# Hand-synchronised two-group cross-attention with LayerNorm: split float32r matmuls, a fixed fill schedule and per-engine loops over the batch

A Trainium2 kernel in raw Bass, reviewed for correctness before it was run.

## The reference

~~~python
import numpy as np
import jax
import jax.numpy as jnp
def _softmax(x, axis=-1):
    return jax.nn.softmax(x, axis=axis)
def _gelu(x):
    return jax.nn.gelu(x, approximate=True)
def _silu(x):
    return jax.nn.silu(x)
def _sigmoid(x):
    return jax.nn.sigmoid(x)
def _layernorm(x, axis=-1, eps=1e-05):
    m = jnp.mean(x, axis=axis, keepdims=True)
    v = jnp.var(x, axis=axis, keepdims=True)
    return (x - m) / jnp.sqrt(v + eps)
def _scatter_add(tgt, idx, src, axis=0):
    return tgt.at[idx].add(src)
def _segment_sum(src, seg, n):
    return jax.ops.segment_sum(src, seg, n)
kernel_name = 'mk_xattn_seq_d1_seqx_r2_822750'
def setup_inputs(seed: int=0):
    np.random.seed(seed)
    _w = jnp.asarray
    def _rec_inputs():
        import jax
        import jax.numpy as jnp
        _rk = jax.random.key(seed)
        x = -0.0002928 + 1 * jax.random.normal(jax.random.fold_in(_rk, 1), (16, 512, 512), jnp.float32)
        _lenS = 512 - jax.random.randint(jax.random.fold_in(_rk, 7), (16,), 0, max(1, 512 // 4) + 1, jnp.int32)
        _lenS2 = 512 - jax.random.randint(jax.random.fold_in(_rk, 8), (16,), 0, max(1, 512 // 4) + 1, jnp.int32)
        _ctx_1024P = jax.random.normal(jax.random.fold_in(_rk, 11), (16, 16, 512), jnp.float32)
        _ctx_1024c = jax.random.dirichlet(jax.random.fold_in(_rk, 511), 0.3 * jnp.ones((16,), jnp.float32), (16, 512))
        _ctx_1024t = jnp.einsum('bsk,bkd->bsd', _ctx_1024c, _ctx_1024P)
        _ctx_1024t = _ctx_1024t * jax.lax.rsqrt(jnp.mean(jnp.square(_ctx_1024t)) + 1e-12) * 0.953939
        ctx_1024 = -1.39393e-06 + 0.999914 * (_ctx_1024t + 0.3 * jax.random.normal(jax.random.fold_in(_rk, 611), (16, 512, 512), jnp.float32))
        _validS = jnp.arange(512)[None, :] < _lenS[:, None]
        _validS2 = jnp.arange(512)[None, :] < _lenS2[:, None]
        _causal = jnp.tril(jnp.ones((512, 512), dtype=bool))
        mask_Bx1xSxS2_fk1 = jnp.where(jnp.broadcast_to(_validS2[:, None, None, :], (16, 1, 512, 512)), 1.0, 0.0).astype(jnp.float32)
        return (x, ctx_1024, mask_Bx1xSxS2_fk1)
    x, ctx_1024, mask_Bx1xSxS2_fk1 = _rec_inputs()
    def _L0_xattn_setup():
        import jax, jax.numpy as jnp
        import numpy as np
        B, S, D = (2, 1024, 512)
        H, DH = (16, 64)
        LN_EPS = 1e-05
        key = jax.random.key(seed)
        ks = jax.random.split(key, 12)
        scale = 1.0 / np.sqrt(D)
        inp = {'q': jax.random.normal(ks[0], (B, S, D), jnp.float32), 'k': jax.random.normal(ks[1], (B, S, D), jnp.float32), 'v': jax.random.normal(ks[2], (B, S, D), jnp.float32), 'mask': (jax.random.uniform(ks[3], (B, 1, S, S)) < 0.9).astype(jnp.float32), 'Wq': jax.random.normal(ks[4], (D, H * DH), jnp.float32) * scale, 'bq': jnp.zeros((H * DH,), jnp.float32), 'Wk': jax.random.normal(ks[5], (D, H * DH), jnp.float32) * scale, 'bk': jnp.zeros((H * DH,), jnp.float32), 'Wv': jax.random.normal(ks[6], (D, H * DH), jnp.float32) * scale, 'bv': jnp.zeros((H * DH,), jnp.float32), 'Wo': jax.random.normal(ks[7], (H * DH, D), jnp.float32) * scale, 'bo': jnp.zeros((D,), jnp.float32), 'gamma': jnp.ones((D,), jnp.float32), 'beta': jnp.zeros((D,), jnp.float32)}
        return inp
    _L0_xattn_all = _L0_xattn_setup()
    _L0_xattn_in = {k: v for k, v in _L0_xattn_all.items() if k in ('Wq', 'bq', 'Wk', 'bk', 'Wv', 'bv', 'Wo', 'bo', 'gamma', 'beta')}
    del _L0_xattn_all
    return {'x': x, 'ctx_1024': ctx_1024, 'mask_Bx1xSxS2_fk1': mask_Bx1xSxS2_fk1, 'L0_xattn_Wq': _L0_xattn_in['Wq'], 'L0_xattn_bq': _L0_xattn_in['bq'], 'L0_xattn_Wk': _L0_xattn_in['Wk'], 'L0_xattn_bk': _L0_xattn_in['bk'], 'L0_xattn_Wv': _L0_xattn_in['Wv'], 'L0_xattn_bv': _L0_xattn_in['bv'], 'L0_xattn_Wo': _L0_xattn_in['Wo'], 'L0_xattn_bo': _L0_xattn_in['bo'], 'L0_xattn_gamma': _L0_xattn_in['gamma'], 'L0_xattn_beta': _L0_xattn_in['beta']}
def reference(x, ctx_1024, mask_Bx1xSxS2_fk1, L0_xattn_Wq, L0_xattn_bq, L0_xattn_Wk, L0_xattn_bk, L0_xattn_Wv, L0_xattn_bv, L0_xattn_Wo, L0_xattn_bo, L0_xattn_gamma, L0_xattn_beta):
    import jax
    import jax.numpy as jnp
    def _L0_xattn_ref(q, k, v, mask, Wq, bq, Wk, bk, Wv, bv, Wo, bo, gamma, beta):
        import jax, jax.numpy as jnp
        import numpy as np
        B, S, D = (2, 1024, 512)
        H, DH = (16, 64)
        LN_EPS = 1e-05
        b, s, _ = q.shape
        Q = (q @ Wq + bq).reshape(b, s, H, DH).transpose(0, 2, 1, 3)
        K = (k @ Wk + bk).reshape(b, s, H, DH).transpose(0, 2, 1, 3)
        V = (v @ Wv + bv).reshape(b, s, H, DH).transpose(0, 2, 1, 3)
        scores = jnp.einsum('bhqd,bhkd->bhqk', Q, K) / jnp.sqrt(jnp.float32(DH))
        scores = scores * mask
        attn = jax.nn.softmax(scores, axis=-1)
        ctx = jnp.einsum('bhqk,bhkd->bhqd', attn, V)
        ctx = ctx.transpose(0, 2, 1, 3).reshape(b, s, H * DH)
        out = ctx @ Wo + bo
        x = q + out
        mu = jnp.mean(x, axis=-1, keepdims=True)
        var = jnp.var(x, axis=-1, keepdims=True)
        return (x - mu) * jax.lax.rsqrt(var + LN_EPS) * gamma + beta
    x = _L0_xattn_ref(x, ctx_1024, ctx_1024, mask_Bx1xSxS2_fk1, L0_xattn_Wq, L0_xattn_bq, L0_xattn_Wk, L0_xattn_bk, L0_xattn_Wv, L0_xattn_bv, L0_xattn_Wo, L0_xattn_bo, L0_xattn_gamma, L0_xattn_beta)
    return x
_drawn_inputs = setup_inputs
def setup_inputs(seed=0):
    import zlib
    import numpy as np
    out = dict(_drawn_inputs(seed))
    spreads = {'L0_xattn_bq': (0.0, 0.35),
     'L0_xattn_bk': (0.0, 2.0),
     'L0_xattn_bv': (0.0, 0.1),
     'L0_xattn_bo': (0.0, 0.1),
     'L0_xattn_gamma': (1.0, 0.2),
     'L0_xattn_beta': (0.0, 0.1)}
    factors = {}
    for name, (base, spread) in spreads.items():
        noise = np.random.default_rng([zlib.crc32(name.encode()), seed]).standard_normal(out[name].shape)
        drawn = base * np.exp(spread * noise) if base else spread * noise
        out[name] = jnp.asarray(drawn.astype(out[name].dtype))
    for name, factor in factors.items():
        out[name] = (out[name] * factor).astype(out[name].dtype)
    return out
~~~

## The kernel

A first version; none has passed the check yet.

The kernel computes masked cross-attention, output projection, residual and LayerNorm in raw Bass, eight heads at a time, passing the first group's sum through a DRAM tensor `partial`. Each matmul operand is split into a float32r high part and a remainder, so a few fast products recover near-fp32 accuracy. A static `FILL_SCHEDULE` places projections, input transposes and output products between the attention steps of each head. Every hand-over uses a monotonic semaphore whose expected value is computed from the batch, head and tile index.

~~~python
from contextlib import ExitStack
import concourse.bass as bass
from concourse import mybir
F32 = mybir.dt.float32
F32R = mybir.dt.float32r
ALU = mybir.AluOpType
ACT = mybir.ActivationFunctionType
P = 128
B, S, D = 16, 512, 512
H, DH = 16, 64
GROUPS = 2
GH = H // GROUPS
GW = GH * DH
PAIRS = GH // 2
QT, KT, DT = S // P, S // P, D // P
SCORE_SCALE = 1.0 / 8.0
LN_EPS = 1e-05
RAW_SLOTS = 4
NX = QT + KT
NSTAGED = NX + KT
DMA = 16
SCORE_BANKS, PT_BANKS, FREE_STAGES = 2, 2, 2
CTX_BANKS = 1
FILL_SCHEDULE = [
    (0, 0, "K", 1), (0, 2, "Q", 1), (0, 4, "B", 0), (0, 5, "B", 1), (0, 6, "B", 2), (0, 7, "B", 3),
    (1, 2, "K", 2), (1, 5, "Q", 2),
    (2, 5, "K", 3), (3, 2, "Q", 3),
    (3, 4, "X", 0), (3, 5, "X", 1), (3, 6, "X", 2), (3, 7, "X", 3),
    (4, 0, "X", 4), (4, 1, "X", 5), (4, 2, "X", 6), (4, 3, "X", 7),
    (4, 6, "K", 0),
    (5, 0, "A", 0), (5, 2, "A", 1), (5, 4, "A", 2), (5, 5, "A", 3),
    (6, 2, "Q", 0),
    (7, 4, "V", 0), (7, 5, "V", 1), (7, 6, "V", 2), (7, 7, "V", 3),
]
FILL_BANKS = 3
FILL_BANK = {(kind, k): n % FILL_BANKS for n, (_, _, kind, k) in enumerate(FILL_SCHEDULE)}
def fills(slot, step, first, last):
    for s, t, kind, k in FILL_SCHEDULE:
        if (s, t) != (slot, step):
            continue
        ahead = kind in "XV" or (kind in "KQ" and k == 0)
        if (kind == "B" and first) or (ahead and last):
            continue
        yield kind, k
def fill_step(kind, k):
    return next((s, t) for s, t, kd, i in FILL_SCHEDULE if (kd, i) == (kind, k))
def cross_attention(nc, x, c, mask, wq, bq, wk, bk, wv, bv, wo, bo, gamma, beta, out):
    ctx = ExitStack()
    with ctx:
        def sb(name, shape, dt=F32):
            return ctx.enter_context(nc.sbuf_tensor(name, shape, dt))
        def ps(name, shape):
            return ctx.enter_context(nc.psum_tensor(name, shape, F32))
        def sem(name):
            return ctx.enter_context(nc.semaphore(name))
        partial = nc.dram_tensor("partial", (B, S, D), F32, kind="Internal").ap()
        w_hi = {w: sb(f"w{w}_hi", [P, DT, GW], F32R) for w in "qkv"}
        w_lo = {w: sb(f"w{w}_lo", [P, DT, GW], F32R) for w in "qkv"}
        w_hi["o"] = sb("wo_hi", [P, PAIRS, D], F32R)
        w_lo["o"] = sb("wo_lo", [P, PAIRS, D], F32R)
        xT = {t: (sb(f"{t}T_hi", [P, DT, S], F32R), sb(f"{t}T_lo", [P, DT, S], F32R)) for t in "cx"}
        q_stack = sb("q_stack", [P, 2, 2, S], F32R)
        k_twice = sb("k_twice", [P, 2, 2, 2, S], F32R)
        v_sb = sb("v_sb", [P, KT, 2 * GW], F32R)
        mask_sb = sb("mask_sb", [P, QT, S])
        acc = sb("acc", [P, QT, D])
        raw = sb("raw", [P, RAW_SLOTS, D])
        stage = sb("stage", [P, 2, S])
        probs = sb("probs", [P, 2, QT, S])
        pT_hi = sb("pT_hi", [P, KT, S], F32R)
        pT_lo = sb("pT_lo", [P, KT, S], F32R)
        ctxT_hi = sb("ctxT_hi", [P, 2, S], F32R)
        ctxT_lo = sb("ctxT_lo", [P, 2, S], F32R)
        crossed = sb("crossed", [P, S])
        ctxT = sb("ctxT", [P, S])
        gamma_b, beta_b, bo_b = sb("gamma_b", [P, D]), sb("beta_b", [P, D]), sb("bo_b", [P, D])
        ident = sb("ident", [P, P])
        bias_col = {n: sb(f"b{n}_col", [P, GROUPS * PAIRS]) for n in "qkv"}
        row_max, neg_max = sb("row_max", [P, 2, QT]), sb("neg_max", [P, 2, QT])
        row_sum, inv_sum = sb("row_sum", [P, 2, QT]), sb("inv_sum", [P, 2, QT])
        stats, moments = sb("stats", [P, QT, 6]), sb("moments", [P, QT, 2])
        eps4, half4 = sb("eps4", [P, QT]), sb("half4", [P, QT])
        var_eps, rstd = sb("var_eps", [P, QT]), sb("rstd", [P, QT])
        score_ps = ps("score_ps", [P, SCORE_BANKS, S])
        pT_ps = ps("pT_ps", [P, PT_BANKS, S])
        ctx_ps = ps("ctx_ps", [P, S])
        fill_ps = ps("fill_ps", [P, FILL_BANKS, S])
        consts_in = sem("consts_in")
        consts_set = sem("consts_set")
        w_in = {w: sem(f"w_in_{w}") for w in "qkvo"}
        w_hi_done = sem("w_hi_done")
        w_split = sem("w_split")
        raw_in = [sem(f"raw_in{r}") for r in range(RAW_SLOTS)]
        mask_in = [sem(f"mask_in{q}") for q in range(QT)]
        acc_in = [sem(f"acc_in{q}") for q in range(QT)]
        stored = [sem(f"stored{q}") for q in range(QT)]
        x_ready = sem("x_ready")
        v_ready = sem("v_ready")
        staged = sem("staged")
        stage_hi = sem("stage_hi")
        stage_split = sem("stage_split")
        qk_ready = sem("qk_ready")
        qk_hi = sem("qk_hi")
        qk_lo = sem("qk_lo")
        k_dup = [[sem(f"k_dup{i}{a}") for a in "ab"] for i in range(2)]
        s_ready = sem("s_ready")
        masked = sem("masked")
        max_negated = sem("max_negated")
        exp_done = sem("exp_done")
        sum_inverted = sem("sum_inverted")
        p_ready = sem("p_ready")
        t_ready = sem("t_ready")
        pT_hi_done = sem("pT_hi_done")
        pT_split = sem("pT_split")
        pv_ready = sem("pv_ready")
        ctx_crossed = sem("ctx_crossed")
        ctx_added = sem("ctx_added")
        ctx_hi_done = sem("ctx_hi_done")
        ctx_split = sem("ctx_split")
        out_ready = sem("out_ready")
        acc_added = sem("acc_added")
        bo_added = sem("bo_added")
        stats_done = sem("stats_done")
        moments_done = sem("moments_done")
        eps_added = sem("eps_added")
        rstd_done = sem("rstd_done")
        centered = sem("centered")
        normed = sem("normed")
        waits_passed = sem("waits_passed")
        def staged_no(n, kind, k):
            return n * NSTAGED + (k if kind == "X" else NX + k) + 1
        def qk_no(n, kind, p):
            return n * 2 * PAIRS + 2 * p + (kind == "Q") + 1
        def out_no(n, kind, q):
            return n * 2 * QT + (q if kind == "A" else QT + q) + 1
        def fill_read(n, kind, k):
            if kind in "XV":
                return staged, staged_no(n, kind, k)
            if kind in "KQ":
                return qk_lo, qk_no(n, kind, k)
            return acc_added, out_no(n, kind, k)
        def batch_of(it, slot, kind, k):
            if kind == "B":
                return it - 1
            return it + 1 if kind in "XV" or (kind in "KQ" and k == 0) else it
        def batches(eng, prologue, body, epilogue):
            for g in range(GROUPS):
                prologue(g)
                body(g, 0, True, False)
                with eng.Fori(1, B - 1) as b:
                    body(g, b, False, False)
                body(g, B - 1, False, True)
                epilogue(g)
        def wait_alone(eng, semaphore, value):
            eng.wait_ge(semaphore, value)
            if not isinstance(value, int):
                eng.sem_inc(waits_passed, 1)
        def head_at(it, slot, last):
            if slot + 1 < GH:
                return it, slot + 1
            return (None, None) if last else (it + 1, 0)
        def v_part(tile, lo):
            view = v_sb[:, tile, :].rearrange("p (j a e) -> p j a e", a=4, e=DH)
            return view[:, :, 1:3, :] if lo else view[:, :, 0:4:3, :]
        block = ctx.enter_context(nc.Block())
        @block.sync
        def _(sp):
            for n, vec in (("q", bq), ("k", bk), ("v", bv)):
                with nc.allow_non_contiguous_dma(reason="once, 1024 values to columns"):
                    sp.dma_start(bias_col[n][:, :], vec.rearrange("(j p) -> p j", p=P)).then_inc(consts_in, DMA)
            for dst, vec in ((gamma_b, gamma), (beta_b, beta), (bo_b, bo)):
                sp.dma_start(dst[:, :], vec.partition_broadcast(P)).then_inc(consts_in, DMA)
            def load_raw(n, b, j):
                if isinstance(n, int) and n * NX + j < RAW_SLOTS:
                    pass
                else:
                    sp.wait_ge(x_ready, n * NX + j - RAW_SLOTS + 1)
                src, t = (c, j) if j < KT else (x, j - KT)
                sp.dma_start(raw[:, j % RAW_SLOTS, :], src[b, t * P:(t + 1) * P, :]).then_inc(
                    raw_in[j % RAW_SLOTS], DMA)
            def load_mask(n, b, q):
                if not (isinstance(n, int) and n == 0):
                    sp.wait_ge(masked, (n * GH - 1) * QT + q + 1 + SCORE_BANKS)
                sp.dma_start(mask_sb[:, q, :], mask[b, 0, q * P:(q + 1) * P, :]).then_inc(mask_in[q], DMA)
            def load_acc(g, it, b, q, first):
                if not (isinstance(it, int) and it == 0):
                    sp.wait_ge(stored[q], it * DMA)
                src = (x, partial)[g]
                sp.dma_start(acc[:, q, :], src[b, q * P:(q + 1) * P, :]).then_inc(acc_in[q], DMA)
            def store(g, it, b, q):
                if g == 0:
                    sp.wait_ge(acc_added, out_no(it, "B", q))
                else:
                    sp.wait_ge(normed, (it - B) * QT + q + 1)
                dst = (partial, out)[g]
                sp.dma_start(dst[b, q * P:(q + 1) * P, :], acc[:, q, :]).then_inc(stored[q], DMA)
            def prologue(g):
                if g:
                    sp.wait_ge(out_ready, out_no(g * B - 1, "B", QT - 1))
                cols = slice(g * GW, (g + 1) * GW)
                for i, (w, mat) in enumerate((("q", wq), ("k", wk), ("v", wv), ("o", wo))):
                    if i >= 2:
                        sp.wait_ge(w_split, 4 * g + i - 1)
                    src = mat[cols, :].rearrange("(j p) n -> p j n", p=P) if w == "o" else \
                        mat[:, cols].rearrange("(j p) n -> p j n", p=P)
                    sp.dma_start(probs[:, i % 2, :, :], src).then_inc(w_in[w], DMA)
                    if i < 2:
                        for j in range(4 * i, 4 * i + 4):
                            if i == 0:
                                load_raw(g * B, 0, j)
                for j in range(RAW_SLOTS, NX):
                    load_raw(g * B, 0, j)
                for q in range(QT):
                    load_mask(g * B, 0, q)
            def body(g, b, first, last):
                it = b + g * B
                if not last:
                    for j in range(RAW_SLOTS):
                        load_raw(it + 1, b + 1, j)
                for q in range(QT):
                    if not first:
                        store(g, it - 1, b - 1, q)
                for q in range(QT):
                    load_acc(g, it, b, q, first)
                if not last:
                    for j in range(RAW_SLOTS, NX):
                        load_raw(it + 1, b + 1, j)
                    for q in range(QT):
                        load_mask(it + 1, b + 1, q)
            def epilogue(g):
                for q in range(QT):
                    store(g, g * B + B - 1, B - 1, q)
            batches(sp, prologue, body, epilogue)
            for q in range(QT):
                sp.wait_ge(stored[q], GROUPS * B * DMA)
        @block.tensor
        def _(pe):
            def three_products(bank, lhs, rhs, tiles, more=None):
                todo = [(a, r, t) for t in tiles for a, r in ((0, 0), (1, 0), (0, 1))]
                for n, (a, r, t) in enumerate(todo):
                    mm = nc.tensor.matmul(bank, lhs(a, t), rhs(r, t), start=(n == 0), stop=(n == len(todo) - 1))
                return mm
            def fill(n, kind, k, free):
                if free is not None:
                    pe.wait_ge(*free)
                bank = fill_ps[:, FILL_BANK[kind, k], :]
                if kind == "X":
                    pe.wait_ge(raw_in[k % RAW_SLOTS], (n * (NX // RAW_SLOTS) + k // RAW_SLOTS + 1) * DMA)
                    for t in range(DT):
                        mm = nc.tensor.transpose(bank[:, t * P:(t + 1) * P], raw[:, k % RAW_SLOTS, t * P:(t + 1) * P],
                                                 ident[:, :])
                    mm.then_inc(x_ready, 1)
                elif kind in "KQ":
                    if k == 0:
                        pe.wait_ge(stage_split, staged_no(n, "X", NX - 1 if kind == "Q" else KT - 1) + FREE_STAGES)
                    w = kind.lower()
                    act = xT["x" if kind == "Q" else "c"]
                    three_products(bank, lambda a, t: (w_hi, w_lo)[a][w][:, t, k * P:(k + 1) * P],
                                   lambda r, t: act[r][:, t, :], range(DT)).then_inc(qk_ready, 1)
                elif kind == "V":
                    three_products(bank, lambda a, t: xT["c"][a][:, t, k * P:(k + 1) * P],
                                   lambda r, t: (w_hi, w_lo)[r]["v"][:, t, :], range(DT)).then_inc(v_ready, 1)
                else:
                    pair0 = 0 if kind == "A" else 2
                    if k == 0:
                        pe.wait_ge(ctx_split, n * PAIRS + pair0 + 2)
                    three_products(bank, lambda a, t: (ctxT_hi, ctxT_lo)[a][:, t % 2, k * P:(k + 1) * P],
                                   lambda r, t: (w_hi, w_lo)[r]["o"][:, t, :], (pair0, pair0 + 1)).then_inc(out_ready, 1)
            def scores(n, h, q):
                par, ab = (h // 2) % 2, h % 2
                if q == 0:
                    pe.wait_ge(qk_lo, qk_no(n, "Q", h // 2))
                    pe.wait_ge(k_dup[par][ab], (n * 2 + h // 4 + 1) * DMA)
                pe.wait_ge(masked, (n * GH + h) * QT + q + 1)
                bank = score_ps[:, q % SCORE_BANKS, :]
                qs = q_stack[:, par, ab, q * P:(q + 1) * P]
                nc.tensor.matmul(bank, qs, k_twice[:, par, ab, 0, :], start=True, stop=False)
                nc.tensor.matmul(bank, qs, k_twice[:, par, ab, 1, :], start=False, stop=True).then_inc(s_ready, 1)
            def transposes(it, h, t):
                if t == 0:
                    pe.wait_ge(p_ready, (it * GH + h + 1) * QT)
                pe.wait_ge(pT_split, (it * GH + h) * KT + t + 1)
                for q in range(QT):
                    mm = nc.tensor.transpose(pT_ps[:, t % PT_BANKS, q * P:(q + 1) * P],
                                             probs[:, h % 2, q, t * P:(t + 1) * P], ident[:, :])
                mm.then_inc(t_ready, 1)
            def values(it, h, t):
                if h == 0 and t == 0:
                    pe.wait_ge(stage_split, staged_no(it, "V", KT - 1) + FREE_STAGES)
                if t == 0:
                    pe.wait_ge(ctx_added, it * GH + h + 1)
                pe.wait_ge(pT_split, (it * GH + h) * KT + t + 1 + PT_BANKS)
                v = v_sb[:, t, h * P:(h + 1) * P]
                nc.tensor.matmul(ctx_ps[:, :], v, pT_hi[:, t, :], start=(t == 0), stop=False)
                mm = nc.tensor.matmul(ctx_ps[:, :], v, pT_lo[:, t, :], start=False, stop=(t == KT - 1))
                if t == KT - 1:
                    mm.then_inc(pv_ready, 1)
            def prologue(g):
                n = g * B
                if g == 0:
                    pe.wait_ge(consts_set, 4)
                users = {}
                for kind, k in [("X", j) for j in range(NX)] + [("K", 0), ("Q", 0)] + [("V", t) for t in range(KT)]:
                    bank = FILL_BANK[kind, k]
                    free = users.get(bank)
                    if free is None and g:
                        free = (acc_added, out_no(n - 1, "B", QT - 1))
                    if kind == "K":
                        pe.wait_ge(w_split, 4 * g + 4)
                    fill(n, kind, k, free)
                    users[bank] = fill_read(n, kind, k)
                for q in range(QT):
                    if n == 0 and q < SCORE_BANKS:
                        pe.wait_ge(masked, q + 1)
                    scores(n, 0, q)
            def body(g, b, first, last):
                it = b + g * B
                users = {FILL_BANK["V", t]: fill_read(it, "V", t) for t in range(KT)}
                for slot in range(GH):
                    for step in range(8):
                        if step < 4:
                            transposes(it, slot, step)
                            n, h = head_at(it, slot, last)
                            if n is not None:
                                scores(n, h, step)
                        else:
                            values(it, slot, step - 4)
                        for kind, k in fills(slot, step, first, last):
                            n = batch_of(it, slot, kind, k)
                            bank = FILL_BANK[kind, k]
                            fill(n, kind, k, users[bank])
                            users[bank] = fill_read(n, kind, k)
            def epilogue(g):
                it = g * B + B - 1
                users = {FILL_BANK["A", q]: fill_read(it, "A", q) for q in range(QT)}
                for q in range(QT):
                    bank = FILL_BANK["B", q]
                    fill(it, "B", q, users[bank])
                    users[bank] = fill_read(it, "B", q)
            batches(pe, prologue, body, epilogue)
        @block.scalar
        def _(act):
            def evacuate(n, kind, k):
                bank = fill_ps[:, FILL_BANK[kind, k], :]
                if kind in "XV":
                    i = staged_no(n, kind, k)
                    act.wait_ge(*((x_ready, n * NX + k + 1) if kind == "X" else (v_ready, n * KT + k + 1)))
                    act.wait_ge(stage_split, i)
                    slot = (k if kind == "X" else NX + k) % 2
                    nc.scalar.activation(stage[:, slot, :], bank, ACT.Copy).then_inc(staged, 1)
                elif kind in "KQ":
                    act.wait_ge(qk_ready, qk_no(n, kind, k))
                    for ab, part in ((0, slice(0, DH)), (1, slice(DH, P))):
                        dst = k_twice[part, k % 2, ab, 0, :] if kind == "K" else q_stack[part, k % 2, ab, :]
                        last = nc.scalar.activation(dst, bank[part, :], ACT.Identity,
                                                    bias=bias_of(kind, n, k)[part, :])
                    last.then_inc(qk_hi, 1)
            group = [0]
            def bias_of(kind, n, k):
                col = group[0] * PAIRS + k
                return bias_col[kind.lower()][:, col:col + 1]
            def duplicate_keys(n, p):
                act.wait_ge(qk_lo, qk_no(n, "K", p))
                for ab, (a, z) in ((0, (slice(0, DH), slice(DH, P))), (1, (slice(DH, P), slice(0, DH)))):
                    act.dma_start(k_twice[z, p % 2, ab, :, :].bitcast(F32),
                                  k_twice[a, p % 2, ab, :, :].bitcast(F32)).then_inc(k_dup[p % 2][ab], DMA)
            def exponentials(n, h, half):
                act.wait_ge(max_negated, (n * GH + h) * 2 + half + 1)
                for q in (2 * half, 2 * half + 1):
                    nc.scalar.activation(probs[:, h % 2, q, :], probs[:, h % 2, q, :], ACT.Exp,
                                         bias=neg_max[:, h % 2, q:q + 1],
                                         accum_out=row_sum[:, h % 2, q:q + 1]).then_inc(exp_done, 1)
            def transposed_hi(it, h, t):
                act.wait_ge(t_ready, (it * GH + h) * KT + t + 1)
                nc.scalar.activation(pT_hi[:, t, :], pT_ps[:, t % PT_BANKS, :], ACT.Copy).then_inc(pT_hi_done, 1)
            def cross(it, h):
                act.wait_ge(pv_ready, it * GH + h + 1)
                dst, src = (slice(0, DH), slice(DH, P)) if h % 2 == 0 else (slice(DH, P), slice(0, DH))
                nc.scalar.activation(crossed[dst, :], ctx_ps[src, :], ACT.Copy).then_inc(ctx_crossed, 1)
            def prologue(g):
                group[0] = g
                if g == 0:
                    act.wait_ge(consts_in, 6 * DMA)
                n = g * B
                for i, w in enumerate("qkvo"):
                    act.wait_ge(w_in[w], (g + 1) * DMA)
                    nc.scalar.activation(w_hi[w][:, :, :], probs[:, i % 2, :, :], ACT.Copy).then_inc(w_hi_done, 1)
                for j in range(NX):
                    evacuate(n, "X", j)
                evacuate(n, "K", 0)
                duplicate_keys(n, 0)
                evacuate(n, "Q", 0)
                for t in range(KT):
                    evacuate(n, "V", t)
                exponentials(n, 0, 0)
                exponentials(n, 0, 1)
            def body(g, b, first, last):
                it = b + g * B
                for slot in range(GH):
                    n, h = head_at(it, slot, last)
                    for step in range(8):
                        if step < 4:
                            transposed_hi(it, slot, step)
                        if step == 0 and slot > 0:
                            cross(it, slot - 1)
                        if n is not None and step in (3, 5):
                            exponentials(n, h, (step - 3) // 2)
                        for kind, k in fills(slot, step, first, last):
                            evacuate(batch_of(it, slot, kind, k), kind, k)
                            if kind == "K":
                                duplicate_keys(batch_of(it, slot, kind, k), k)
                cross(it, GH - 1)
            batches(act, prologue, body, lambda g: None)
        @block.vector
        def _(dve):
            nc.vector.sem_inc(masked, SCORE_BANKS)
            nc.vector.sem_inc(pT_split, PT_BANKS)
            nc.vector.sem_inc(ctx_added, CTX_BANKS)
            group = [0]
            def mask_and_max(n, h, q):
                if h == 0:
                    dve.wait_ge(mask_in[q], (n + 1) * DMA)
                wait_alone(dve, s_ready, (n * GH + h) * QT + q + 1)
                nc.vector.tensor_tensor_reduce(
                    out=probs[:, h % 2, q, :], in0=score_ps[:, q % SCORE_BANKS, :], in1=mask_sb[:, q, :],
                    scale=SCORE_SCALE, scalar=-3.0e38, op0=ALU.mult, op1=ALU.max,
                    accum_out=row_max[:, h % 2, q:q + 1]).then_inc(masked, 1)
            def invert_sums(n, h, half):
                dve.wait_ge(exp_done, (n * GH + h) * QT + 2 * half + 2)
                cols = slice(2 * half, 2 * half + 2)
                nc.vector.reciprocal(inv_sum[:, h % 2, cols], row_sum[:, h % 2, cols]).then_inc(sum_inverted, 1)
            def transposed_lo(it, h, t):
                dve.wait_ge(pT_hi_done, (it * GH + h) * KT + t + 1)
                nc.vector.tensor_tensor(pT_lo[:, t, :], pT_ps[:, t % PT_BANKS, :], pT_hi[:, t, :],
                                        ALU.subtract).then_inc(pT_split, 1)
            def add_context(it, h):
                dve.wait_ge(ctx_crossed, it * GH + h + 1)
                if h % 2 == 0 and not (isinstance(it, int) and it == 0 and h == 0):
                    dve.wait_ge(ctx_split, it * PAIRS + h // 2)
                part = slice(0, DH) if h % 2 == 0 else slice(DH, P)
                col = group[0] * PAIRS + h // 2
                nc.vector.scalar_tensor_tensor(
                    out=ctxT[part, :], in0=ctx_ps[part, :], scalar=bias_col["v"][part, col:col + 1],
                    in1=crossed[part, :], op0=ALU.add, op1=ALU.add).then_inc(ctx_added, 1)
            def evacuate(n, kind, k):
                bank = fill_ps[:, FILL_BANK[kind, k], :]
                if kind in "KQ":
                    dve.wait_ge(qk_hi, qk_no(n, kind, k))
                    col = group[0] * PAIRS + k
                    for ab, part, other in ((0, slice(0, DH), slice(DH, P)), (1, slice(DH, P), slice(0, DH))):
                        hi = k_twice[part, k % 2, ab, 0, :] if kind == "K" else q_stack[part, k % 2, ab, :]
                        lo = k_twice[part, k % 2, ab, 1, :] if kind == "K" else q_stack[other, k % 2, ab, :]
                        last = nc.vector.scalar_tensor_tensor(
                            out=lo, in0=bank[part, :], scalar=bias_col[kind.lower()][part, col:col + 1], in1=hi,
                            op0=ALU.add, op1=ALU.subtract)
                    last.then_inc(qk_lo, 1)
                elif kind in "AB":
                    dve.wait_ge(out_ready, out_no(n, kind, k))
                    if kind == "A":
                        dve.wait_ge(acc_in[k], (n + 1) * DMA)
                        if group[0] == 0:
                            dve.wait_ge(bo_added, n * QT + k + 1)
                    else:
                        dve.wait_ge(acc_added, out_no(n, "A", k))
                    nc.vector.tensor_tensor(acc[:, k, :], bank, acc[:, k, :], ALU.add).then_inc(acc_added, 1)
            def layer_norm(it, slot, step):
                n = it - B
                if slot == 1 and step < 4:
                    dve.wait_ge(acc_added, out_no(it, "B", step))
                    nc.vector.bn_stats(stats[:, step, :], acc[:, step, :]).then_inc(stats_done, 1)
                elif slot == 1:
                    q = step - 4
                    wait_alone(dve, stats_done, n * QT + q + 1)
                    nc.vector.bn_aggr(moments[:, q, :], stats[:, q, :]).then_inc(moments_done, 1)
                elif slot == 2 and step < 4:
                    dve.wait_ge(moments_done, (n + 1) * QT)
                    nc.vector.scalar_tensor_tensor(
                        out=acc[:, step, :], in0=acc[:, step, :], scalar=moments[:, step, 0:1], in1=gamma_b[:, :],
                        op0=ALU.subtract, op1=ALU.mult).then_inc(centered, 1)
                elif slot == 2:
                    q = step - 4
                    dve.wait_ge(rstd_done, n + 1)
                    dve.wait_ge(centered, n * QT + q + 1)
                    nc.vector.scalar_tensor_tensor(
                        out=acc[:, q, :], in0=acc[:, q, :], scalar=rstd[:, q:q + 1], in1=beta_b[:, :],
                        op0=ALU.mult, op1=ALU.add).then_inc(normed, 1)
            def prologue(g):
                group[0] = g
                if g == 0:
                    dve.wait_ge(consts_in, 6 * DMA)
                n = g * B
                for i, w in enumerate("qkvo"):
                    dve.wait_ge(w_hi_done, 4 * g + i + 1)
                    nc.vector.tensor_tensor(w_lo[w][:, :, :], probs[:, i % 2, :, :], w_hi[w][:, :, :],
                                            ALU.subtract).then_inc(w_split, 1)
                evacuate(n, "K", 0)
                evacuate(n, "Q", 0)
                for q in range(QT):
                    mask_and_max(n, 0, q)
                invert_sums(n, 0, 0)
                invert_sums(n, 0, 1)
            def body(g, b, first, last):
                it = b + g * B
                for slot in range(GH):
                    n, h = head_at(it, slot, last)
                    for step in range(8):
                        if step < 4:
                            transposed_lo(it, slot, step)
                            if n is not None:
                                mask_and_max(n, h, step)
                        if step == 1 and slot > 0:
                            add_context(it, slot - 1)
                        if n is not None and step in (4, 6):
                            invert_sums(n, h, (step - 4) // 2)
                        for kind, k in fills(slot, step, first, last):
                            evacuate(batch_of(it, slot, kind, k), kind, k)
                        if g == 1 and not first and slot in (1, 2):
                            layer_norm(it - 1, slot, step)
                add_context(it, GH - 1)
            def epilogue(g):
                it = g * B + B - 1
                for q in range(QT):
                    evacuate(it, "B", q)
                if g == 1:
                    for slot in (1, 2):
                        for step in range(8):
                            layer_norm(it, slot, step)
            batches(dve, prologue, body, epilogue)
        @block.gpsimd
        def _(pool):
            nc.gpsimd.sem_inc(stage_split, FREE_STAGES)
            nc.gpsimd.memset(ident[:, :], 0.0).then_inc(consts_set, 1)
            nc.gpsimd.memset(eps4[:, :], LN_EPS).then_inc(consts_set, 1)
            nc.gpsimd.memset(half4[:, :], -0.5).then_inc(consts_set, 1)
            pool.wait_ge(consts_set, 3)
            nc.gpsimd.affine_select(out=ident[:, :], in_=ident[:, :], compare_op=ALU.not_equal, fill=1.0, base=0,
                                    pattern=[[-1, P]], channel_multiplier=1).then_inc(consts_set, 1)
            def split_staged(n, kind, k):
                i = staged_no(n, kind, k)
                wait_alone(pool, staged, i)
                if kind == "X":
                    hi, lo = (z[:, :, (k % KT) * P:(k % KT + 1) * P] for z in xT["c" if k < KT else "x"])
                    src = stage[:, k % 2, :].rearrange("p (t s) -> p t s", t=DT)
                else:
                    hi, lo = v_part(k, False), v_part(k, True)
                    src = stage[:, (NX + k) % 2, :].rearrange("p (j a e) -> p j a e", a=2, e=DH)
                nc.gpsimd.tensor_scalar(hi, src, 1.0, 1.0, ALU.mult, ALU.mult).then_inc(stage_hi, 1)
                pool.wait_ge(stage_hi, i)
                nc.gpsimd.tensor_tensor(lo, src, hi, ALU.subtract).then_inc(stage_split, 1)
            def negate_max(n, h, half):
                wait_alone(pool, masked, (n * GH + h) * QT + 2 * half + 2 + SCORE_BANKS)
                cols = slice(2 * half, 2 * half + 2)
                nc.gpsimd.tensor_scalar(neg_max[:, h % 2, cols], row_max[:, h % 2, cols], -1.0, 1.0, ALU.mult,
                                        ALU.mult).then_inc(max_negated, 1)
            def normalize(n, h, half):
                wait_alone(pool, sum_inverted, (n * GH + h) * 2 + half + 1)
                for q in (2 * half, 2 * half + 1):
                    nc.gpsimd.tensor_scalar(probs[:, h % 2, q, :], probs[:, h % 2, q, :], inv_sum[:, h % 2, q:q + 1],
                                            1.0, ALU.mult, ALU.mult).then_inc(p_ready, 1)
            def split_context(it, p):
                i = it * PAIRS + p + 1
                wait_alone(pool, ctx_added, it * GH + 2 * p + 2 + CTX_BANKS)
                nc.gpsimd.tensor_scalar(ctxT_hi[:, p % 2, :], ctxT[:, :], 1.0, 1.0, ALU.mult,
                                        ALU.mult).then_inc(ctx_hi_done, 1)
                pool.wait_ge(ctx_hi_done, i)
                nc.gpsimd.tensor_tensor(ctxT_lo[:, p % 2, :], ctxT[:, :], ctxT_hi[:, p % 2, :],
                                        ALU.subtract).then_inc(ctx_split, 1)
            def add_bo(it, q):
                pool.wait_ge(acc_in[q], (it + 1) * DMA)
                nc.gpsimd.tensor_tensor(acc[:, q, :], acc[:, q, :], bo_b[:, :], ALU.add).then_inc(bo_added, 1)
            def inverse_deviation(it):
                n = it - B
                pool.wait_ge(moments_done, (n + 1) * QT)
                nc.gpsimd.tensor_tensor(var_eps[:, :], moments[:, :, 1], eps4[:, :], ALU.add).then_inc(eps_added, 1)
                pool.wait_ge(eps_added, n + 1)
                nc.gpsimd.tensor_tensor(rstd[:, :], var_eps[:, :], half4[:, :], ALU.pow).then_inc(rstd_done, 1)
            def prologue(g):
                if g == 0:
                    pool.wait_ge(consts_in, 6 * DMA)
                n = g * B
                for j in range(NX):
                    split_staged(n, "X", j)
                for t in range(KT):
                    split_staged(n, "V", t)
                for half in range(2):
                    negate_max(n, 0, half)
                for half in range(2):
                    normalize(n, 0, half)
            def body(g, b, first, last):
                it = b + g * B
                for slot in range(GH):
                    n, h = head_at(it, slot, last)
                    for step in range(8):
                        if n is not None and step in (2, 4):
                            negate_max(n, h, (step - 2) // 2)
                        if n is not None and step in (5, 7):
                            normalize(n, h, (step - 5) // 2)
                        if step == 2 and slot in (2, 4, 6):
                            split_context(it, slot // 2 - 1)
                        if g == 0 and slot == 3 and step < 4:
                            add_bo(it, step)
                        if g == 1 and not first and slot == 2 and step == 0:
                            inverse_deviation(it - 1)
                        for kind, k in fills(slot, step, first, last):
                            if kind in "XV":
                                split_staged(batch_of(it, slot, kind, k), kind, k)
                split_context(it, PAIRS - 1)
            def epilogue(g):
                if g == 1:
                    inverse_deviation(g * B + B - 1)
            batches(pool, prologue, body, epilogue)
_INS = ['x', 'ctx_1024', 'mask_Bx1xSxS2_fk1', 'L0_xattn_Wq', 'L0_xattn_bq', 'L0_xattn_Wk', 'L0_xattn_bk',
        'L0_xattn_Wv', 'L0_xattn_bv', 'L0_xattn_Wo', 'L0_xattn_bo', 'L0_xattn_gamma', 'L0_xattn_beta']
def kernel(**inputs):
    import numpy as _np
    import concourse.bacc as _bacc
    from concourse import mybir as _mybir
    from concourse.bass_utils import run_bass_kernel_spmd as _run
    nc = _bacc.Bacc("TRN2", target_bir_lowering=False, num_devices=1, dynamic_dma_scratch_size=1024)
    arrays, args = {}, []
    for name in _INS:
        a = _np.ascontiguousarray(inputs[name])
        arrays[f"in_{name}"] = a
        args.append(nc.dram_tensor(f"in_{name}", a.shape, _mybir.dt.from_np(a.dtype), kind="ExternalInput").ap())
    args.append(nc.dram_tensor("out_0", (B, S, D), F32, kind="ExternalOutput").ap())
    cross_attention(nc, *args)
    r = _run(nc, [arrays], core_ids=[0])
    return r.results[0]["out_0"]
~~~

## The check

The check is the build for the chip, then a run in the instruction-level simulator with its race detector on. The run must end, and the outputs must be finite and agree with the reference within bounds. The ways it can end:

A. it passes
B. a data race: two accesses to the same memory (SBUF, PSUM or DRAM) that nothing orders, a PSUM bank conflict among them
C. a semaphore race: a wait that different increments can meet, or an increment or clear that is not ordered with a wait and can change what the wait sees
D. deadlock or hang: instructions wait on each other for ever, whether the build finds the cycle, the simulator stops, or the run times out
E. NaN or inf turns up in an output or on the way
F. wrong values: finite, but they differ from the reference by more than the check allows
G. a read of memory that was never written or still holds another tile's data, or an access out of bounds
H. the build refuses the kernel: no space, an operand or instruction that the hardware rules do not allow, or a check of the builder such as low-precision accumulation
I. the chip stops the program with an error

## The review, before the run

**Fill banks.** `FILL_BANK` numbers 28 entries mod 3. A body starts with bank 0 = V3, bank 1 = V1 and bank 2 = V2, which matches the last users left by the prologue or the previous trip. `users` then follows each skip under `first` and `last`. The epilogue starts from A3, A1 and A2, which is also right. K and Q banks are freed by `qk_lo`. It follows `qk_hi`, so ACT and DVE never read one bank together.

**Counts.** Execution order is K0, Q0, K1, Q1 … Q3, matching `qk_no`. X0–7 then V0–3 matches `staged_no`, and A then B matches `out_no`. Initial credits agree with their waits: `masked` +2, `pT_split` +2, `ctx_added` +1, `stage_split` +2. In `values`, `it * GH + h + 1` therefore means that head h-1 has been added.

**Reuse in flight.**
- `k_twice` parity 0: head 5 is scored at slot 4 steps 0–3, and the next K0 comes at (4,6). Parity 1: head 7 is scored in slot 6, and K1 comes at (0,0). Q follows the same pattern.
- `v_sb` is single. Tile k is last read by `values(it, 7, k)`, and V k is issued after it in the same PE step.
- `ctxT_hi[:, 0]` is rewritten by pair 2 only after head 5's `pv_ready`, which follows A3 at (5,5).
- `xT` for context is last read by K3 at (2,5); X0 starts at (3,4). Q3 at (3,2) precedes X4.
- `pT_hi` is rewritten after the next head's transposes, which follow the earlier `values` on PE.
- `probs` as weight staging: SP waits for the last `out_ready` before group 1, and for `w_split` before each slot's second use.
- `acc` and `partial`: the load waits on `stored[q] >= it * DMA`, which also orders group 1's reads after group 0's writes.

**Same-engine hazards.** Read-after-write pairs carry waits: `stage_hi`, `ctx_hi_done`, `stats_done`, `moments_done`, `centered`, `eps_added`, and `acc_added` for B after A. The Trainium skill's VectorE page says the pipeline drain does not make the VectorE pairs among these safe.

**Deadlock.** Same-step waits run PE to ACT to DVE, with Pool work consumed in later steps. `duplicate_keys` blocks ACT on DVE's `qk_lo`, but everything DVE needs first was issued earlier by ACT. SP's stores wait on slot 0 or slot 2, its late raw loads on slot 3 and its masks on slot 6. None feeds an earlier event.

**DMA semaphores.** Each raw, mask, accumulator and key-copy semaphore has one transfer in flight. The six constant loads are awaited as a total of 96. `waits_passed` has two incrementing engines and no waiter.

**Layout and numerics.** Even heads hold V as hi|lo and odd heads as lo|hi, so `cross` plus `add_context` sums the right halves. Bias columns `group*4 + h//2` match the flat head index. The mask multiplies scores as in the reference. `bo` is added once, in group 0. The normalised probabilities make the later `bv` addition exact in algebra.

**Space.** PSUM is 2+2+1+3 = 8 banks. SBUF is about 220,064 bytes per partition. The Trainium skill's SBUF page gives 224 KiB active with 16 KiB normally reserved. That default would leave too little, so the fit depends on `dynamic_dma_scratch_size=1024`. No DMA is issued from GpSimd.

**Operands.** The strided `view[:, :, 0:4:3, :]` has three free dimensions, within the three-dimensional patterns of a tensor-tensor instruction. Inputs share a start partition. The SBUF inputs of the K/Q remainder and the context add start together.

**Least trusted place.** `duplicate_keys` writes a float32r tensor through `.bitcast(F32)` on a plain copy. The values were already rounded, so the numbers are right, but a builder check on the producers of float32r operands could object. `ALU.pow` on GpSimd, and `tensor_tensor_reduce` with a max, come next.

Chances: A 48%, B 9%, C 5%, D 6%, E 2%, F 9%, G 2%, H 17%, I 2%.

Forecast: A

## The result

The version passed the check.

## Why

The pass settles that this build and simulated run ended, that the race detector reported no fault, and that the outputs met the bounds. No other version is shown, so every slip named below is not run.

**Key copies.** `duplicate_keys` sends two DMAs per pair, and each has its own semaphore: `k_dup[p % 2][ab]`. Pairs 0 and 2 share a parity. Head 0 waits for `(2n + 1) * 16` and head 4 for `(2n + 2) * 16`. PE has waited on both copies of pair 0, for heads 0 and 1, before it issues K2 at (1,2), so each semaphore has one transfer in flight. With one semaphore for both halves and the same count, partial increments of the two copies could meet head 0's wait. The Trainium skill's DMA page says that an intermediate count does not tell which bytes have landed.

**Fill banks.** In the body and the epilogue each fill waits on its bank's last reader through `users[bank]`. K1, the first fill of a body, has index 0 and bank 0. V0 and V3 have indices 24 and 27, so bank 0's last user is V3, as the dictionary records. For K and Q the release is `qk_lo`, the later of the two readers. Releasing on `qk_hi` would let PE overwrite the bank while DVE forms the remainder.

**Single buffers inside the schedule.** K3 at (2,5) is the last reader of the context half of `xT`, and X0 starts at (3,4). PE order and the chain `x_ready`, `staged` then put Pool's write after that read. With X0 ahead of K3 nothing would hold Pool's write behind K3's read, and K3 could read rows of the next batch. `ctxT` has one copy. Every even head but the run's first overwrites it after `dve.wait_ge(ctx_split, it * PAIRS + h // 2)`, when the previous pair has been split. An indirect chain leads the same way: Pool issues that split before the `normalize` calls whose `p_ready` leads through PE and ACT to the `transposed_lo` that DVE runs before this add. The wait states the order directly.

**Credits.** `masked` starts at 2. Score tile i waits for `i + 1`, so tile `i - 2` has left its bank. DVE's `s_ready` wait is one-based with no credit, and Pool's `masked` wait adds `SCORE_BANKS`. Without that term Pool could negate a maximum two tiles too early.

**Hand-over between groups.** Group 1's first read of `partial` has `it = 16`, so `sp.wait_ge(stored[q], it * DMA)` asks for 256, which is all 16 stores of that row block. A count restarted from the group's own batch index would already be met when group 1 starts.

**Numbers.** `q_stack` holds the high part and the remainder on opposite halves. `k_twice` holds the key on both halves, so the two score matmuls give all four products. `v_part` puts hi and lo at chunks 0, 1 for an even head and lo and hi at chunks 2, 3 for an odd head, and `cross` moves one half beside the other so that `add_context` can sum them.

**Space.** The tensors take 220,064 bytes per partition out of 229,376. The usual 16 KiB reserve leaves about 208 KiB, which is too little. The build's acceptance agrees with `dynamic_dma_scratch_size=1024` making the room.

The result does not show the error margin, whether fewer products would do, whether the `.bitcast(F32)` in `duplicate_keys` is needed, or what `waits_passed` is for, since nothing waits on it.

## On a chip

Open on a chip are the real rounding of float32r operands and results, the accuracy of `Exp` and of GpSimd's `ALU.pow`, and whether the runtime accepts the smaller DMA scratch. The scratch question rests on the size rule cited in the review and on the code, which issues no DMA from GpSimd; for the numerics, nothing shown compares the simulator with silicon.

## The review in hindsight

The forecast was right. The deciding step was the reuse section, which placed the last read and next write of `k_twice`, `v_sb`, `ctxT_hi` and `xT` at named slots and steps, together with the count check on the initial credits.

There are at least two real gaps. The review never traced `ctxT`, a single-copy buffer shared by all pairs. The line `dve.wait_ge(ctx_split, it * PAIRS + h // 2)` and Pool's `split_context` calls, in slots 2, 4 and 6 and at the end of the body, would have closed it. It also stated that "Each raw, mask, accumulator and key-copy semaphore has one transfer in flight" without working it out. The waits on `x_ready`, `masked` and `stored` in the load functions show it for the first three. PE's two `k_dup` waits per pair show it for the key copies.

The doubts left under "Least trusted place" concerned what the builder and simulator accept. The code alone could not close those, and the result did.

## What to carry to other kernels

In a hand-synchronised kernel with a static schedule, write down for each single-copy buffer the slot and step of its last read and of its next write, then name the semaphore chain between them. Check each initial credit against every wait on that semaphore, producers and consumers alike. Give each DMA in flight its own semaphore, or wait for the full total of all that share one. Where a PSUM bank has two readers on different engines, make the second wait for the first, since simultaneous reads of one bank and quadrant collide, and release the bank on the second.
